# A change to a kernel

A Trainium2 kernel in raw Bass. Each change is traced through the code before it is run; then its result is given, and at the end why.

## The inputs

The reference program's inputs, by name, type and shape:

~~~text
x: float32 [4, 512, 512]
cond_2048: float32 [4, 512]
pos_BxS: int32 [4, 512]
mask_1x1xSxS_ff0: float32 [1, 1, 512, 512]
L0_cond_Wqkv: float32 [1536, 512]
L0_cond_q_bias: float32 [512]
L0_cond_v_bias: float32 [512]
L0_cond_scale_mul_log: float32 [1, 16, 1, 1]
L0_cond_Wproj: float32 [512, 512]
L0_cond_bproj: float32 [512]
L0_cond_Wada: float32 [3072, 512]
L0_cond_bada: float32 [3072]
L0_cond_Wfc1: float32 [2048, 512]
L0_cond_bfc1: float32 [2048]
L0_cond_Wfc2: float32 [512, 2048]
L0_cond_bfc2: float32 [512]
L1_cond_W_ada: float32 [1024, 512]
L1_cond_b_ada: float32 [1024]
L1_cond_Wq: float32 [512, 512]
L1_cond_Wkd: float32 [128, 512]
L1_cond_Wku: float32 [128, 128]
L1_cond_Wvu: float32 [128, 128]
L1_cond_Wo: float32 [512, 512]
L2_cond_ln1_w: float32 [512]
L2_cond_ln1_tw: float32 [512, 512]
L2_cond_ln2_w: float32 [512]
L2_cond_ln2_tw: float32 [512, 512]
L2_cond_Wq: float32 [512, 512]
L2_cond_Wk: float32 [64, 512]
L2_cond_Wv: float32 [64, 512]
L2_cond_Wo: float32 [512, 512]
L2_cond_Wg: float32 [2048, 512]
L2_cond_Wu: float32 [2048, 512]
L2_cond_Wd: float32 [512, 2048]
L3_cond_W1: float32 [8, 64, 256]
L3_cond_b1: float32 [8, 256]
L3_cond_W2: float32 [8, 256, 64]
L3_cond_b2: float32 [8, 64]
L3_cond_emb_W: float32 [512, 1024]
L3_cond_emb_b: float32 [1024]
L3_cond_ln_g: float32 [512]
L3_cond_ln_b: float32 [512]
L3_cond_out_W: float32 [512, 512]
L3_cond_out_b: float32 [512]
~~~

## The kernel

This version passes the check below. Parts that the changes do not touch are left out, as marked.

~~~python
from contextlib import ExitStack
import numpy as np
import concourse.bass as bass
from concourse import mybir
F32 = mybir.dt.float32
F32R = mybir.dt.float32r
I32 = mybir.dt.int32
ALU = mybir.AluOpType
ACT = mybir.ActivationFunctionType
AX = mybir.AxisListType
P = 128
B, T, C = 4, 512, 512
NT = T // P
# ... lines 14 to 21 left out
def f32(ap):
    return ap.bitcast(F32)
class Scope:
    def __init__(self, nc, ctx, tag):
        self.nc, self.ctx, self.tag, self.sems = nc, ctx, tag, []
    def sb(self, name, shape, dt=F32):
        return self.ctx.enter_context(self.nc.sbuf_tensor(f"{self.tag}_{name}", shape, dt))
    def ps(self, name, shape, dt=F32):
        return self.ctx.enter_context(self.nc.psum_tensor(f"{self.tag}_{name}", shape, dt))
    def sem(self, name):
        self.sems.append(self.ctx.enter_context(self.nc.semaphore(f"{self.tag}_{name}")))
        return self.sems[-1]
# ... lines 34 to 57 left out
def bcast_rows(ap, n=P):
    return bass.AP(ap.tensor, ap.offset, [[0, n]] + list(ap.ap))
# ... lines 60 to 66 left out
def modulation_bias(v, R, g, ps):
    raw = ps[:, 0:NK * B].rearrange("p (m b) -> p m b", b=B)
    bias = R.mb[:, g, :, None].to_broadcast([P, NK, B])
# ... lines 70 to 74 left out
def condition(nc, R, D):
    with ExitStack() as ctx:
        S = Scope(nc, ctx, "cond")
# ... lines 78 to 86 left out
        w_in = [S.sem(f"w_in{i}") for i in range(RING)]
        small_in, x_in, silu_done, mod_mm, gam_mm = (
            S.sem(n) for n in ("small_in", "x_in", "silu_done", "mod_mm", "gam_mm"))
        mod_read = S.sem("mod_read")
        id_zero, id_done, rows_done, rows_out, tabs = (
            S.sem(n) for n in ("id_zero", "id_done", "rows_done", "rows_out", "tabs"))
        with nc.Block() as block:
            @block.sync
            def _(sp):
# ... lines 96 to 107 left out
                sp.dma_start(D["gam_rows"].rearrange("g b c -> b g c"), grow[:]).then_inc(rows_out, 16)
# ... lines 109 to 111 left out
            def _(pool):
                pool.memset(R.ident[:], 0.0).then_inc(id_zero, 1)
# ... lines 114 to 139 left out
            def _(v):
# ... lines 141 to 148 left out
                for i in range(2):
                    v.wait_ge(gam_mm, i + 1)
                    v.tensor_tensor(grow[:, 2 * i], pg[i][0:B, :], arow[:, i], ALU.add).then_inc(rows_done, 1)
                    v.drain()
                    v.tensor_tensor(grow[:, 2 * i + 1], grow[:, 2 * i], brow[:, i], ALU.mult).then_inc(rows_done, 1)
# ... lines 154 to 159 left out
        self.tag, self.D, self.NG, self.nk, self.eps, self.rms = tag, D, NG, nk, eps, rms
# ... lines 161 to 163 left out
        self.width = (P, WIN, WIN, WIN) if self.local else tuple(P * c for c in chunks_by_tile)
# ... lines 165 to 168 left out
        self.U = NG * NT
        self.NO = 4 * D // P
# ... lines 171 to 178 left out
def attention(nc, R, D, L, scale_g, shift_g):
    U, NG, QW, KW, SW, NO = L.U, L.NG, L.QW, L.KW, L.SW, L.NO
    QKW = QW + KW
    QKV = QW + KW + L.VW
    HD = L.D
    NTILE = 4 * U
    LAG = 6
    AHEAD = 2 if L is L0 else 1
    NP = 8
# ... lines 188 to 192 left out
    GS = 4 * NT
    is0, is1, is2 = L is L0, L is L1, L is L2
# ... lines 195 to 198 left out
    with ExitStack() as ctx:
        S = Scope(nc, ctx, L.tag)
# ... lines 201 to 221 left out
        if not is0:
            kst = S.sb("kst", [P, NT, L.nks, SW], F32R)
        qT = S.sb("qT", [SW, 4, T], F32R)
        kT = S.sb("kT", [SW, 4 if is0 else 2 * L.nks, P + 3 * WIN if is1 else T], F32R)
        V = S.sb("V", [P, VS, NT, L.VW])
        prob = S.sb("prob", [P, NP, T])
        PT = S.sb("PT", [P, 4, T])
        oTh = S.sb("oTh", [P, NK, T], F32R)
        oTl = S.sb("oTl", [P, NK, T], F32R)
        st6 = S.sb("st6", [P, NT, 6])
        mv = S.sb("mv", [P, NT, 2])
        rs4 = S.sb("rs4", [P, 4, NT])
# ... lines 234 to 240 stand in the diff
        beat = S.sb("beat", [P, NP])
# ... lines 242 to 249 stand in the diff
            cosF = S.sb("cosF", [P, NTAB, HD])
            sinS = S.sb("sinS", [P, NTAB, HD])
            rot = S.sb("rot", [P, NT, QKW])
        if is1:
# ... lines 254 to 258 left out
            VF = S.sb("VF", [P, VS, 3, L.VW])
            wmod = S.sb("wmod", [P, 2, NK, C])
            shift = S.sb("shift", [P, NK, B])
            wmod_in = [S.sem(f"wmod_in{i}") for i in range(2)]
            mod_mm, mod_done = S.sem("mod_mm"), S.sem("mod_done")
            GROUPS = (L2_SCALE1, L2_SCALE2, L3_SCALE, L3_SHIFT)
        if is2:
# ... lines 266 to 268 left out
            half = HD // 2
            ang = prob[:, 0, :].rearrange("p (t h) -> p t h", h=half)
            trn = prob[:, 1, :].rearrange("p (t h) -> p t h", h=half)
            red = prob[:, 2, :].rearrange("p (t h) -> p t h", h=half)
            cosr = prob[:, 3, :].rearrange("p (t h) -> p t h", h=half)
        psS = [S.ps(f"psS{i}", [P, 512]) for i in range(NS)]
        psT = [S.ps(f"psT{i}", [P, 512]) for i in range(2)]
        psO = [S.ps(f"psO{i}", [P, 512]) for i in range(NO)]
        psA = [S.ps(f"psA{i}", [P, 512]) for i in range(2)]
        w_in = [S.sem("w_in0"), S.sem("w_in1")]
        w_hi, w_lo, small_in = (S.sem(n) for n in ("w_hi", "w_lo", "small_in"))
# ... lines 280 to 287 stand in the diff
        ck_mm, ckh_done, ckl_done, tab_dve, tab_act, v_mm, v_done = (
            S.sem(n) for n in ("ck_mm", "ckh_done", "ckl_done", "tab_dve", "tab_act", "v_mm", "v_done"))
        chunks = split_chunks(WCOLS)
        WQ = C if is1 else 640
        EARLY = -(-o_wo // WCH)
        STACK_AT = (9, 11, 13, 14) if is0 else (10, 12, 13, 14)
        usual = {2: 0, 4: 1, 6: 2, 9: 3}
        PROJ_AT = {(0, s): 2 * NT + t for s, t in usual.items()}
        PROJ_AT.update({(NG - 1, s): 2 * NT + t for s, t in usual.items()})
# ... lines 297 to 303 stand in the diff
            n = n % NTILE
            return NS - 2 if n == NTILE - 1 and NTILE % NS else n % NS
        def since(n):
            return next(d for d in range(1, NTILE) if s_bank(n - d) == s_bank(n))
        def w3(w, off, n, k):
            return w[:, off + k * n:off + (k + 1) * n]
# ... lines 310 to 315 stand in the diff
                    if g >= 0 and (more or hg + g < NG):
                        todo.append(("proj", hg + g, x))
                if is0 and (more or hg + 1 < NG) and s in V_AT:
                    todo.append(("v", hg + 1, V_AT.index(s)))
                if not is0 and more and hg == NG - 1:
                    if 0 <= s - PROJ0 < NT:
                        todo.append(("proj", NG, s - PROJ0))
                    if 0 <= s - PROJ0 - NT < 2:
                        todo.append(("kv", NG, s - PROJ0 - NT))
                    if is1 and s - PROJ0 - NT == 2:
                        todo.append(("far", NG, 0))
# ... lines 327 to 334 left out
            if hg < NG and (more or hg < NG - 1):
                if not is0 and s == GS - 5:
                    todo += [("k", hg + 1, i) for i in range(L.nks)]
                if s >= GS - 4:
                    todo.append(("q", hg + 1, s - (GS - 4)))
                    if is0:
                        todo.append(("k", hg + 1, s - (GS - 4)))
            return todo
        START = ([("norm", 0, t) for t in range(NT)] + [("proj", 0, t) for t in range(NT)]
                 + ([("ck", 0, 0)] if is1 else [])
                 + ([("v", 0, 0), ("v", 0, 1)] + [("proj", 1, t) for t in range(NT)] if is0 else
                    [("kv", 0, 0), ("kv", 0, 1)] + ([("far", 0, 0)] if is1 else []))
                 + ([] if is0 else [("k", 0, i) for i in range(L.nks)]))
        for j in range(4):
            START += [("q", 0, j), ("k", 0, j)] if is0 else [("q", 0, j)]
        def banked(first, more, last):
            n_, out = 0, []
            for n in range(NTILE + (OUT_AT[-1] + 2 if last else 0)):
                out.append([(job, (n_ + i) % 2) for i, job in enumerate(jobs(n, first, more))])
                n_ += len(out[-1])
            return out
        def steps(first, more):
            before = [] if first else [((kind, hg - NG, x), i) for (kind, hg, x), i in banked(first, True, False)[-1]]
            for n, todo in enumerate(banked(first, more, not more)):
                m = n - LAG
                yield n, todo, before, None if (first and m < 0) or m > NTILE + CL else m
                before = todo
        with nc.Block() as block:
            @block.sync
            def _(sp):
                if is0:
                    sp.dma_start(mask[:], D["attn_bias"].rearrange("(t p) k -> p t k", p=P)).then_inc(small_in, 16)
                    sp.dma_start(qb[:], bcast_rows(D["q_bias"])).then_inc(small_in, 16)
# ... lines 368 to 371 left out
                else:
                    sp.dma_start(pos[:], D["pos"]).then_inc(small_in, 16)
                    sp.dma_start(invf[:], bcast_rows(D["inv_freq"])).then_inc(small_in, 16)
                    sp.wait_ge(tab_dve, 3)
                for i, (o, n) in enumerate(chunks):
                    if i >= 2:
                        sp.wait_ge(w_lo, i - 1)
                    sp.dma_start(stage[:, i % 2, 0:n], D[L.tag + "_w"][:, o:o + n]).then_inc(w_in[i % 2], 16)
                if is1:
                    for n, g in enumerate(GROUPS):
                        if n >= 2:
                            sp.wait_ge(mod_mm, n - 1)
                        sp.dma_start(wmod[:, n % 2], D["wmod"][g]).then_inc(wmod_in[n % 2], 16)
                if is0:
# ... lines 386 to 393 stand in the diff
                def norm_transposes(bn, t, ps):
                    pe.wait_ge(xn_done, NT * bn + (t + 1))
                    for k in range(NK):
                        mm = pe.transpose(ps[:, k * P:(k + 1) * P], xn[:, t % XS, k * P:(k + 1) * P], R.ident[:])
# ... lines 398 to 411 left out
                def project(b, hg, t, ps):
                    pe.wait_ge(hT_done, NT * (b + hg // NG) + (t + 1))
                    if is0:
                        c0 = hg % NG * 384
# ... lines 416 to 436 left out
                def project_v(hg, i, ps):
                    c0 = hg % NG * 384 + 256
# ... lines 439 to 445 left out
                def out_projection(bo, t, ps):
                    pe.wait_ge(ol_done, NG * NO * (bo + 1))
# ... lines 448 to 454 left out
                def run(job, i, b, bn, bo):
                    kind, hg, x = job
                    g = b * NG + hg
                    for w in freed[i]:
                        pe.wait_ge(*w)
                    if kind == "norm":
                        norm_transposes(bn, x, psA[i])
                        freed[i] = [(hf_done, NT * bn + (x + 1))]
                    elif kind == "mod":
# ... lines 464 to 469 stand in the diff
                    elif kind == "proj":
                        project(b, hg, x, psA[i])
                        freed[i] = [(raw_done, NRAW * (g if is0 else bn) + (x + 1))]
                    elif kind == "v":
                        project_v(hg, x, psA[i])
                        freed[i] = [(v_done, 2 * g + (x + 1))]
                    elif kind == "kv":
                        project_kv(bn, x, psA[i])
                        freed[i] = [(raw_done, NRAW * bn + (NT + x + 1))]
                    elif kind == "far":
# ... lines 480 to 495 left out
                def scores(b, n, first):
# ... lines 497 to 499 left out
                    if qt == 0:
# ... lines 501 to 503 left out
                        elif j == 0:
                            pe.wait_ge(kT_done, L.nks * (g + 1))
                    if n >= since(n) or not first:
                        pe.wait_ge(min_done, b * NTILE + (n - since(n) + 1))
# ... lines 508 to 511 left out
                    elif is1:
# ... lines 513 to 516 left out
                        mm = pe.matmul(out, q, kT[:, hg % 2 * 2 + 1, 0:w], start=False, stop=True)
                    mm.then_inc(s_done, 1)
                def pT_copied(b, m):
                    u, j = divmod(m, 4)
                    return (pT_act, 3 * U * b + (3 * u + j + 1)) if j < 3 else (pT_dve, U * b + (u + 1))
# ... lines 522 to 528 stand in the diff
                        mm = pe.transpose(psT[m % 2][:, c * P:(c + 1) * P], prob[:, m % NP, k0:k0 + P], R.ident[:])
                    mm.then_inc(pT_mm, 1)
                def weigh(b, u, first):
                    hg, qt = divmod(u % U, NT)
                    pe.wait_ge(*pT_copied(b, 4 * u + 2))
                    pe.wait_ge(*pT_copied(b, 4 * u + 3))
# ... lines 535 to 542 stand in the diff
                            o, row = divmod(j * HD, P)
                            v0 = j * HD if L.nk == 4 else 0
                            if is1 and c == 1:
                                v, rows = VF[0:FAR, hg % VS, qt - 1, :], FAR
                            else:
                                v, rows = V[:, hg % VS, qt if is1 else c, v0:v0 + HD], P
                            mm = pe.matmul(psO[o][row:row + HD, qt * P:(qt + 1) * P],
                                           v, PT[0:rows, j, c * P:(c + 1) * P],
                                           start=(c == 0), stop=(c == nk - 1))
                    mm.then_inc(pv_done, 1)
                def batch(b, first, more):
                    q_k = [(qT_done, 4 * NG * b + 4), (kT_done, L.nks * (NG * b + 1))]
                    freed[0], freed[1] = q_k, q_k
                    for n, todo, _, m in steps(first, more):
                        if m is not None and m % 4 == CL and not (first and m == CL):
                            weigh(b, m // 4 - 1, first)
                        if n + AHEAD < NTILE:
                            scores(b, n + AHEAD, first)
                        elif more and n < NTILE:
                            scores(b + 1, n + AHEAD - NTILE, False)
                        if m is not None and m < NTILE:
                            transposes(b, m, first)
                        for job, i in todo:
                            run(job, i, b, b + 1, b - 1 if n < NTILE else b)
# ... lines 567 to 579 left out
            def _(act):
                def norm_evacuate(bn, t, ps):
                    act.wait_ge(lnT_done, NT * bn + (t + 1))
                    for k in range(NK):
                        bias = R.zero[:] if is2 else mod[:, 1, k:k + 1]
                        op = act.activation(xn[:, t % XS, k * P:(k + 1) * P], ps[:, k * P:(k + 1) * P], ACT.Identity,
                                            bias=bias, scale=mod[:, 0, k:k + 1])
                    op.then_inc(hf_done, 1)
                def raw_copy(b, hg, t, ps, start):
# ... lines 589 to 596 left out
                    if is0:
                        act.activation(raw[:, t, hg % 2, :], ps[:, 0:QKW], ACT.Copy).then_inc(raw_done, 1)
# ... lines 599 to 601 left out
                def kv_copy(b, hg, i, ps, start):
# ... lines 603 to 615 left out
                    act.activation(rawv[:, tt, :], src[:, :, VALL:2 * VALL], ACT.Copy).then_inc(raw_done, 1)
# ... lines 617 to 630 left out
                def v_copy(b, hg):
                    bn = b + (1 if hg == NG else 0)
                    act.wait_ge(raw_done, NRAW * (bn + 1))
                    c0 = hg % NG * HD if is1 else 0
                    if is1:
                        act.activation(VF[0:FAR, hg % VS], farv[0:FAR, :, c0:c0 + HD], ACT.Copy)
                    act.activation(V[:, hg % VS], rawv[:, :, c0:c0 + HD], ACT.Copy).then_inc(v_done, 1)
                def run(job, i, b, bn, start=False):
                    kind, hg, x = job
# ... lines 640 to 645 stand in the diff
                        act.activation(ckh[:], psA[i][:], ACT.Copy).then_inc(ckh_done, 1)
                    elif kind == "proj":
                        raw_copy(b, hg, x, psA[i], start)
                    elif kind == "v":
                        act.wait_ge(v_mm, 2 * g + (x + 1))
                        act.activation(V[:, hg % VS, 2 * x:2 * x + 2, :],
                                       psA[i][:, 0:2 * P].rearrange("p (t c) -> p t c", t=2),
                                       ACT.Copy).then_inc(v_done, 1)
                    elif kind == "kv":
                        kv_copy(b, hg, x, psA[i], start)
                    elif kind == "far":
                        act.wait_ge(proj_done, NRAW * (b + (1 if hg == NG else 0)) + NRAW)
                        act.activation(farv[0:FAR], psA[i][0:FAR, 0:3 * P].rearrange("p (q c) -> p q c", c=P),
                                       ACT.Copy).then_inc(raw_done, 1)
                    elif kind == "k":
                        slot = x if is0 else hg % 2 * L.nks + x
                        act.wait_ge(kT_mm, L.nks * g + (x + 1))
                        if is1:
                            k_copy(slot, psA[i]).then_inc(kT_done, 1)
                        else:
                            act.activation(kT[:, slot, :], psA[i][0:SW, :], ACT.Copy).then_inc(kT_done, 1)
                    elif kind == "q":
                        act.wait_ge(qT_mm, 4 * g + (x + 1))
                        act.activation(qT[:, x, :], psA[i][0:SW, :], ACT.Copy).then_inc(qT_done, 1)
                def exps(b, n):
                    w = L.width[n // 4 % NT]
                    act.wait_ge(min_done, b * NTILE + (n + 1))
                    src = prob[:, n % NP, :]
                    act.activation(prob[:, n % NP, 0:w], src[:, 0:w], ACT.Exp, bias=nmin[:, n % NP:n % NP + 1],
                                   scale=-1.0,
                                   accum_out=ssum[:, n % NP:n % NP + 1]).then_inc(exp_done, 1)
                def pT_copy(b, m, first):
                    u, j = divmod(m, 4)
                    w = P * L.parts[u % NT]
                    act.wait_ge(pT_mm, b * NTILE + (m + 1))
                    if not (first and u == 0):
# ... lines 682 to 692 stand in the diff
                        if copy and (m - CL) % 4 > 0:
                            pT_copy(b, m - CL, first)
                        if n < NTILE:
# ... lines 696 to 702 stand in the diff
                        if not is0 and n % GS == VCP and (n // GS < NG - 1 or more and n // GS == NG - 1):
                            v_copy(b, n // GS + 1)
                if is2:
                    sin3 = sinS[:, :, half:]
                    act.wait_ge(tab_dve, 1)
# ... lines 708 to 710 left out
                def split_hi(some):
                    for i in some:
                        o, n = chunks[i]
                        act.wait_ge(w_in[i % 2], 16 * (i // 2 + 1))
                        act.activation(wh[:, o:o + n], stage[:, i % 2, 0:n], ACT.Copy).then_inc(w_hi, 1)
# ... lines 716 to 729 left out
            def _(v):
# ... lines 731 to 749 left out
                def norm_rows(b, t):
# ... lines 751 to 753 left out
                    else:
                        v.tensor_scalar(xn[:, t % XS, :], R.X[:, b * NT + t, :], mv[:, t, 0:1], rs4[:, 1, t:t + 1],
                                        ALU.subtract, ALU.mult).then_inc(xn_done, 1)
# ... lines 757 to 766 left out
                def head_view(ap, c0, n):
                    return ap[:, :, c0:c0 + n * HD].rearrange("p t (j d) -> p t j d", d=HD)
                def of_group(hg):
                    return raw[:, :, hg % NR, :]
                def qk_squares(b, hg):
                    w_hg = hg % NG
                    v.wait_ge(raw_done, NT * (b * NG + hg + 1))
                    x = of_group(hg)
                    v.tensor_tensor(x[:, :, 0:QW], x[:, :, 0:QW],
                                    qb[:, None, w_hg * P:(w_hg + 1) * P].to_broadcast([P, NT, P]), ALU.add)
# ... lines 777 to 783 stand in the diff
                                    sq.rearrange("p t (j d) -> p t j d", d=HD), AX.X, ALU.add)
                    v.drain()
                    v.tensor_scalar_max(nrm[:, 0, :], nrm[:, 0, :], 1e-24)
                    v.drain()
                    rsqrt_guess(v, *qk_tiles)
                def qk_factors(hg):
                    rsqrt_newton(v, *qk_tiles)
                    w_hg = hg % NG
                    r4 = nrm[:, 1, :].rearrange("p (t j) -> p t j", j=8)
# ... lines 793 to 840 left out
                def stack_k(b, hg, start=False):
                    g = b * NG + hg
                    if not start:
                        v.wait_ge(kT_mm, L.nks * g)
# ... lines 845 to 853 left out
                def run(job, i, b, bn, bo):
                    kind, hg, x = job
                    g = b * NG + hg
                    if kind == "mod":
                        v.wait_ge(mod_mm, x + 1)
                        modulation_bias(v, R, GROUPS[x], psA[i]).then_inc(mod_done, 1)
                        if GROUPS[x] == L3_SHIFT:
                            gain, bias = (R.gb[:, n, :, None].to_broadcast([P, NK, B]) for n in range(2))
# ... lines 862 to 866 left out
                    elif kind == "ck":
# ... lines 868 to 872 left out
                        v.tensor_tensor(ckl[:], psA[i][:], f32(ckh[:]), ALU.subtract).then_inc(ckl_done, 1)
                    elif kind == "out":
                        residual(bo, x, psA[i])
                def minima(b, n, first):
                    qt = n // 4 % NT
                    w = L.width[qt]
                    v.wait_ge(s_done, b * NTILE + (n + 1))
                    if not (first and n < NP):
                        v.wait_ge(pT_mm, b * NTILE + (n - NP + 1))
                    other = mask[:, qt, 0:w] if L.masked else R.zero[:, 0:1].to_broadcast([P, w])
                    v.memset(beat[:, n % NP:n % NP + 1], 0.0)
# ... lines 884 to 893 stand in the diff
                    v.wait_ge(pT_mm, b * NTILE + (m + 1))
# ... lines 895 to 913 stand in the diff
                    else:
                        v.tensor_tensor(x, ps[:], x, ALU.add).then_inc(out_done, 1)
                def prepare(b, s, hg):
                    if is0:
# ... lines 918 to 928 left out
                    else:
                        first_half, second_half, cos, add = (6, 7, 8, 9) if hg == NG else (1, 3, 5, 7)
# ... lines 931 to 942 left out
                def batch(b, first, more):
                    for n, _, todo, m in steps(first, more):
                        hg, s = divmod(n, GS)
                        if m is not None and (m - CL) % 4 == 3 and m - CL < NTILE and not (first and m < CL):
                            pT_copy(b, m - CL, first)
# ... lines 948 to 954 stand in the diff
                            if 1 <= s - NORM0 + 6 <= NT:
                                norm_stats(b + 1, s - NORM0 + 5)
                            if s == NORM0 - 2:
                                norm_guess(b + 1)
                                rsqrt_newton(v, *rs_tiles)
                            if s == NORM0 - 1:
                                rsqrt_newton(v, *rs_tiles)
                                rsqrt_newton(v, *rs_tiles)
                            if s - NORM0 - 2 in NORM_T:
# ... lines 964 to 970 stand in the diff
                    v.drain()
                v.wait_ge(small_in, 16 * NSMALL)
                if is2:
                    rope_angles(v, pos, posf, invf, ang, trn, red, cosr, tab_dve)
# ... lines 975 to 1008 left out
                else:
# ... lines 1010 to 1014 left out
                    for i in range(L.nks):
# ... lines 1016 to 1019 left out
                        run(("k", 0, j), banks[("k", 0, j)], 0, 0, 0)
                batch(0, True, True)
                with v.Fori(1, B - 1) as b:
                    batch(b, False, True)
# ... lines 1024 to 1050 stand in the diff
    c1 = 6.28125
    c2 = float(np.float32(np.round((two_pi - c1) * 2 ** 21) / 2 ** 21))
    c3 = float(np.float32(two_pi - c1 - c2))
    rnd = 12582912.0
    pi = 3.1415925
# ... lines 1056 to 1058 left out
    v.tensor_tensor(ang, posf[:, :, None].to_broadcast([P, n, h]), invf[:, None, :].to_broadcast([P, n, h]), ALU.mult)
# ... lines 1060 to 1073 left out
def mlp(nc, R, D, tag, swiglu, eps, scale_g, shift_g):
    NM = 3 if swiglu else 2
    MW = NK * BLK
    MT = BLK // P
    NBLK = HID // BLK
    BODY = 2 * B
    with ExitStack() as ctx:
        S = Scope(nc, ctx, tag)
# ... lines 1082 to 1094 left out
        if not swiglu:
            b1c = S.sb("b1c", [P, 2 * MT])
            G = S.sb("G", [P, B, C])
            share = S.sb("share", [P, NT, C])
            bG = share
# ... lines 1100 to 1102 left out
            wmod_in, mod_mm = S.sem("wmod_in"), S.sem("mod_mm")
# ... lines 1104 to 1106 left out
        w_in = [S.sem(f"w_in{i}") for i in range(2)]
        w_hi, w_lo, small_in, xn_done, lnT_done, hf_done, hT_done, xg_done = (
            S.sem(n) for n in ("w_hi", "w_lo", "small_in", "xn_done", "lnT_done", "hf_done", "hT_done", "xg_done"))
        up_mm, act_done, hid_done, hh_done, hl_done, y_mm, y_read, x_done = (
            S.sem(n) for n in ("up_mm", "act_done", "hid_done", "hh_done", "hl_done", "y_mm", "y_read", "x_done"))
        def mat(w, par, i, k, n):
            return w[:, par, i, k * n:(k + 1) * n]
        with nc.Block() as block:
            @block.sync
            def _(sp):
                def load(blk, par):
                    sp.dma_start(stage[:, par], D[tag + "_w"][blk]).then_inc(w_in[par], 16)
                if not swiglu:
                    sp.dma_start(b1[:], D["b1"]).then_inc(small_in, 16)
                    for b in range(B):
                        sp.dma_start(G[:, b, :], bcast_rows(D["gam_rows"][2, b])).then_inc(small_in, 16)
                        sp.dma_start(bG[:, b, :], bcast_rows(D["gam_rows"][3, b])).then_inc(small_in, 16)
# ... lines 1124 to 1135 left out
            def _(pe):
# ... lines 1137 to 1144 left out
                def down(s0, s):
                    par, g = divmod(s, B)
                    pe.wait_ge(hl_done, s0 * MT + MT * (s + 1))
                    for t in range(NT):
                        if s > 0:
                            pe.wait_ge(y_read, s0 * NT + (NT * (s - 1) + t + 1))
# ... lines 1151 to 1156 left out
                def body(i, first=False):
                    s0 = i * BODY
# ... lines 1159 to 1173 left out
                def up(s0, s):
                    par, g = divmod(s, B)
                    for m in range(MT):
                        if s > 0:
                            pe.wait_ge(hid_done if swiglu else act_done, s0 * MT + (MT * (s - 1) + m + 1))
# ... lines 1179 to 1198 left out
            def _(act):
                def split_hi(par, m, count):
                    act.wait_ge(w_in[par], count)
                    act.activation(wh[:, par, m, :], stage[:, par, m, :], ACT.Copy).then_inc(w_hi, 1)
                for m in range(NM):
                    split_hi(0, m, 16)
                def norm_evacuate(b):
                    for k in range(NK):
# ... lines 1207 to 1209 left out
                        bias = R.zero[:] if swiglu else R.M[:, shift_g, k, b:b + 1]
# ... lines 1211 to 1216 left out
                def body(i, more, first=False):
# ... lines 1218 to 1221 left out
                    for s in range(BODY):
                        par, g = divmod(s, B)
                        for m in range(MT):
# ... lines 1225 to 1232 left out
                            else:
                                if n >= MT:
                                    act.wait_ge(hl_done, i * (BODY * MT) + (n - MT + 1))
                                act.activation(hid[:, m, :], psG[m][:], ACT.Gelu_apprx_tanh,
                                               bias=b1c[:, par * MT + m:par * MT + m + 1]
# ... lines 1238 to 1254 left out
            def _(v):
# ... lines 1256 to 1274 left out
                def norm_row(b, t):
# ... lines 1276 to 1281 left out
                    else:
                        v.tensor_scalar(xn[:, t, :], x, mv[:, n, 0:1], rs4[:, 1, n:n + 1],
                                        ALU.subtract, ALU.mult).then_inc(xn_done, 1)
# ... lines 1285 to 1299 left out
                def residual(i, s, first=False):
                    g = s % B
                    for t in range(NT):
                        v.wait_ge(y_mm, i * (BODY * NT) + (NT * s + t + 1))
                        if swiglu:
                            x = R.X[:, g * NT + t, :]
                            v.tensor_tensor(x, psY[t][:], x, ALU.add).then_inc(y_read, 1)
                        else:
                            if first and s == 0 and t == 0:
                                v.wait_ge(xg_done, 1)
                            if s > 0:
                                v.wait_ge(x_done, i * (BODY * NT) + (NT * (s - 1) + t + 1))
                            v.tensor_tensor(share[:, t, :], psY[t][:], G[:, g, :], ALU.mult).then_inc(y_read, 1)
                def body(i, more, first=False):
                    for s in range(BODY):
                        par, g = divmod(s, B)
                        for m in range(MT):
                            n = MT * s + m
                            v.wait_ge(act_done, i * (BODY * MT) + (n + 1))
                            if swiglu:
                                if n >= MT:
                                    v.wait_ge(hl_done, i * (BODY * MT) + (n - MT + 1))
                                v.tensor_tensor(hid[:, m, :], gate[:, m, :], psU[m][:],
                                                ALU.mult).then_inc(hid_done, 1)
# ... lines 1324 to 1344 left out
            def _(pool):
# ... lines 1346 to 1350 left out
                if not swiglu:
                    pool.wait_ge(small_in, 16 * (1 + 2 * B))
                    for n in range(B * NT):
# ... lines 1354 to 1358 left out
                        add = pool.tensor_tensor(x, x, bG[:, n // NT, :], ALU.add)
                    add.then_inc(xg_done, 1)
                    pool.drain()
                def add_share(i, s):
                    for t in range(NT):
                        pool.wait_ge(y_read, i * (BODY * NT) + (NT * s + t + 1))
                        x = R.X[:, (s % B) * NT + t, :]
                        pool.tensor_tensor(x, x, share[:, t, :], ALU.add).then_inc(x_done, 1)
# ... lines 1367 to 1379 left out
def experts(nc, R, D):
    E, LAT, FFN = 8, 64, 256
    MT = FFN // P
# ... lines 1383 to 1386 left out
    with ExitStack() as ctx:
        S = Scope(nc, ctx, "l3")
# ... lines 1389 to 1411 left out
        w_in = [S.sem(f"w_in{i}") for i in range(2)]
        w_hi, w_lo, small_in, xs_done, xT_mm, xT_done = (
            S.sem(n) for n in ("w_hi", "w_lo", "small_in", "xs_done", "xT_mm", "xT_done"))
        h_mm, h_done, hh_done, hl_pool, hl_dve, y_mm, yf_done, yf_mm, yn_done = (
            S.sem(n) for n in ("h_mm", "h_done", "hh_done", "hl_pool", "hl_dve", "y_mm", "yf_done", "yf_mm",
                               "yn_done"))
        yT_mm, z_done, zT_done, out_mm, xo_done, out_done, stored = (
            S.sem(n) for n in ("yT_mm", "z_done", "zT_done", "out_mm", "xo_done", "out_done", "stored"))
        chunks = split_chunks(WCOLS)
        with nc.Block() as block:
            @block.sync
            def _(sp):
                sp.dma_start(b1[:], D["l3_b1"]).then_inc(small_in, 16)
                sp.dma_start(b2[:], D["l3_b2"]).then_inc(small_in, 16)
                sp.dma_start(ob[:], bcast_rows(D["l3_ob"])).then_inc(small_in, 16)
# ... lines 1427 to 1430 left out
                for b in range(B):
                    sp.wait_ge(out_done, NT * (b + 1))
                    sp.dma_start(D["out"][b].rearrange("(t p) c -> p t c", p=P),
                                 R.X[:, NT * b:NT * b + NT, :]).then_inc(stored, 16)
                sp.wait_ge(stored, 16 * B)
            @block.tensor
            def _(pe):
# ... lines 1438 to 1453 left out
                def up(b, e):
                    pe.wait_ge(xT_done, b * E + (e + 1))
                    for m in range(MT):
# ... lines 1457 to 1459 left out
                        c0 = e * FFN + m * P
# ... lines 1461 to 1499 left out
                def batch(b, first):
                    turn[0] = 0
                    x_transposes(b)
                    up(b, 0)
                    for e in range(E):
                        if e + 1 < E:
                            up(b, e + 1)
                        down(b, e, first)
                        if e + 1 == HALF and not first:
                            finish(b - 1)
                        if e >= HALF and not first:
                            out_projection(b - 1, [e - HALF])
                    y_transposes(b)
                    ring.clear()
                    if not first:
                        pe.wait_ge(out_done, NT * b)
# ... lines 1516 to 1523 left out
            def _(act):
                turn = [0]
                for i, (o, n) in enumerate(chunks):
                    act.wait_ge(w_in[i % 2], 16 * (i // 2 + 1))
                    act.activation(wh[:, o:o + n], stage[:, i % 2, 0:n], ACT.Copy).then_inc(w_hi, 1)
                def hidden(b, e):
                    for m in range(MT):
# ... lines 1531 to 1534 left out
                        act.activation(hid[:, m, :], psH[m][:], ACT.Gelu, bias=b1[:, n:n + 1]).then_inc(h_done, 1)
                def finish(b):
                    for k in range(NK):
# ... lines 1538 to 1540 left out
                        act.activation(z[:, k % 2, :], psX[turn[0] % 2][:], ACT.Silu,
                                       bias=mod[:, 1, k:k + 1], scale=mod[:, 0, k:k + 1]).then_inc(z_done, 1)
                        turn[0] += 1
                def batch(b, first):
                    turn[0] = 0
                    for e in range(E):
                        act.wait_ge(xT_mm, b * E + (e + 1))
                        act.activation(xT[:, e, :], psX[turn[0] % 2][:], ACT.Copy).then_inc(xT_done, 1)
                        turn[0] += 1
                    hidden(b, 0)
                    for e in range(E):
                        if e + 1 < E:
                            hidden(b, e + 1)
                        if e + 1 == HALF and not first:
                            finish(b - 1)
                            turn[0] += NT
                        if e % 2 == 1:
                            k = e // 2
                            act.wait_ge(y_mm, b * E + (e + 1))
                            act.activation(yf[:, k, :], psY[k][:], ACT.Identity,
                                           bias=b2[:, k:k + 1]).then_inc(yf_done, 1)
# ... lines 1562 to 1568 left out
            def _(v):
# ... lines 1570 to 1592 left out
                def norm_y(b):
# ... lines 1594 to 1605 left out
                    for t in range(NT):
                        v.tensor_scalar(y[:, t, :], psY[t][:], mv[:, t, 0:1], rs4[:, 1, t:t + 1],
                                        ALU.subtract, ALU.mult).then_inc(yn_done, 1)
# ... lines 1609 to 1616 left out
                def residual(b, tiles):
                    v.wait_ge(xo_done, b + 1)
                    for t in tiles:
                        v.wait_ge(out_mm, NT * b + (t + 1))
                        x = R.X[:, bass.ds(b * NT + t, 1), :].rearrange("p o c -> p (o c)")
                        v.tensor_tensor(x, psX[turn[0] % 2][:], x, ALU.add).then_inc(out_done, 1)
                        turn[0] += 1
                def batch(b, first, last=False):
                    turn[0] = E
                    hidden_hi(b, 0, first)
                    for e in range(E):
                        if e + 1 < E:
                            hidden_hi(b, e + 1, first)
                        if e + 1 == HALF and not first:
                            finish(b - 1)
                        if e >= HALF and not first:
                            residual(b - 1, [e - HALF])
                        if e in (1, 2) and not last:
                            x_parts(b + 1, (0, 1) if e == 1 else (2, 3))
                    norm_y(b)
# ... lines 1637 to 1650 left out
            def _(pool):
                pool.wait_ge(small_in, 48)
                with pool.Fori(0, B) as b:
                    for e in range(E):
# ... lines 1655 to 1657 left out
                        if e == 1:
                            for t in range(NT):
                                x = R.X[:, bass.ds(b * NT + t, 1), :].rearrange("p o c -> p (o c)")
                                add = pool.tensor_tensor(x, x, ob[:], ALU.add)
                            add.then_inc(xo_done, 1)
def build(nc, D):
    with ExitStack() as ctx:
        R = Scope(nc, ctx, "res")
        R.X = R.sb("X", [P, B * NT, C])
        R.ident = R.sb("ident", [P, P])
        R.identr = R.sb("identr", [P, P], F32R)
        R.M = R.sb("M", [P, NMOD, NK, B])
        R.cT = R.sb("cT", [P, NK, B])
        R.sc = R.sb("sc", [P, NK, B])
        R.mb = R.sb("mb", [P, NMOD, NK])
        R.gb = R.sb("gb", [P, 2, NK])
        R.smB = R.sb("smB", [P, 16])
        R.vb = R.sb("vb", [P, NK])
        R.zero = R.sb("zero", [P, 1])
# ... lines 1677 to 1752 left out
def kernel(**inputs):
# ... lines 1754 to 1757 left out
    D = {k[3:]: nc.dram_tensor(k, v.shape, mybir.dt.from_np(v.dtype), kind="ExternalInput").ap()
         for k, v in arrays.items()}
    D["gam_rows"] = nc.dram_tensor("gam_rows", (4, B, C), F32, kind="Internal").ap()
    D["out"] = nc.dram_tensor("out", (B, T, C), F32, kind="ExternalOutput").ap()
# ... lines 1762 to 1764 left out
~~~

## The check

Each version is built for the chip and then run in the instruction-level simulator with its race detector on. The run must end, and the outputs must be finite and agree with the reference within bounds. A version can fail by a data race, a semaphore race, a deadlock, NaN or inf, wrong values, a read of memory that it has not written, or a refusal by the build. The simulator fills memory that was never written with NaN and refuses most reads of bytes that still belong to an earlier tile.

## Change 1, to the kernel above

~~~diff
--- before.py
+++ after.py
@@ -234,7 +234,8 @@
         mod = S.sb("mod", [P, 2, NK])
         nmin = S.sb("nmin", [P, NP])
         ssum = S.sb("ssum", [P, NP])
-        rinv = S.sb("rinv", [P, NP])
+        rinv = S.sb("rinv", [P, 2, NO, P])
+        rT = S.sb("rT", [P, NO, T])
         stage = prob[:, 0:8].rearrange("p s t -> p (s t)").rearrange("p (r w) -> p r w", w=WCH)
         if L.masked:
             mask = S.sb("mask", [P, NT, L.width[-1]])
@@ -242,8 +243,7 @@
         if is0:
             qb = S.sb("qb", [P, C])
             G = S.sb("G", [P, C])
-            bG = S.sb("bG", [P, C])
-            nrm = S.sb("nrm", [P, 4, 4 * 8])
+            nrm = S.sb("nrm", [P, 3, 4 * 8])
             sq = xn[:].rearrange("p r c -> p (r c)").rearrange("p (t w) -> p t w", w=QKW)
         if L.rope:
             NTAB = NT if is1 else B * NT
@@ -280,8 +280,9 @@
         xn_done, lnT_done, hf_done, hT_done = (S.sem(n) for n in ("xn_done", "lnT_done", "hf_done", "hT_done"))
         proj_done, raw_done, st_done, kst_done = (S.sem(n) for n in ("proj_done", "raw_done", "st_done", "kst_done"))
         qT_mm, kT_mm, qT_done, kT_done = (S.sem(n) for n in ("qT_mm", "kT_mm", "qT_done", "kT_done"))
-        s_done, min_done, exp_done, rinv_done, p_done = (
-            S.sem(n) for n in ("s_done", "min_done", "exp_done", "rinv_done", "p_done"))
+        s_done, min_done, exp_done, rinv_done = (
+            S.sem(n) for n in ("s_done", "min_done", "exp_done", "rinv_done"))
+        rT_mm, rT_done, on_done = (S.sem(n) for n in ("rT_mm", "rT_done", "on_done"))
         pT_mm, pT_act, pT_dve, pv_done, oh_done, ol_done = (
             S.sem(n) for n in ("pT_mm", "pT_act", "pT_dve", "pv_done", "oh_done", "ol_done"))
         out_mm, out_done, g_in, xg_done = (S.sem(n) for n in ("out_mm", "out_done", "g_in", "xg_done"))
@@ -297,7 +298,8 @@
         PROJ_AT.update({(NG - 2, 10): 2 * NT, (NG - 2, 11): 2 * NT + 1, (NG - 1, 0): NT + 2, (NG - 1, 1): NT + 3})
         V_AT = (7, 8)
         MOD_AT = (21, 22, 36, 37)
-        OUT_AT = (9, 10, 11, 20) if is0 else (12, 13, 14, 15)
+        OUT_AT = (10, 11, 19, 21) if is0 else (12, 13, 14, 15)
+        RT_AT = {9: (0, 0), 2: (-1, 1)}
         NRAW = NT if is0 else NT + 3 if is1 else NT + 2
         NSMALL = 3 if is1 else 2
         def s_bank(n):
@@ -310,6 +312,8 @@
         def jobs(n, first, more):
             hg, s = divmod(n, GS)
             todo = []
+            if s in RT_AT and n <= NTILE + 2 and not (first and n == 2):
+                todo.append(("rT", hg + RT_AT[s][0], RT_AT[s][1]))
             if hg < NG:
                 if is0:
                     g, x = divmod(PROJ_AT.get((hg if hg >= NG - 2 else 0, s), -1), NT)
@@ -386,8 +390,9 @@
                     for b in range(B):
                         if b > 0:
                             sp.wait_ge(out_done, NT * b)
+                        sp.dma_start(G[:], bcast_rows(D["gam_rows"][1, b])).then_inc(g_in, 16)
+                        sp.wait_ge(xg_done, b + 1)
                         sp.dma_start(G[:], bcast_rows(D["gam_rows"][0, b])).then_inc(g_in, 16)
-                        sp.dma_start(bG[:], bcast_rows(D["gam_rows"][1, b])).then_inc(g_in, 16)
             @block.tensor
             def _(pe):
                 freed = {0: [], 1: []}
@@ -464,6 +469,14 @@
                         pe.wait_ge(wmod_in[x % 2], 16 * (x // 2 + 1))
                         modulation_products(pe, R, GROUPS[x], wmod[:, x % 2], psA[i]).then_inc(mod_mm, 1)
                         freed[i] = [(mod_done, x + 1)]
+                    elif kind == "rT":
+                        pe.wait_ge(rinv_done, 2 * g + x + 1)
+                        for o in range(NO):
+                            for t in range(2):
+                                c0 = (2 * o + t) * P
+                                mm = pe.transpose(psA[i][:, c0:c0 + P], rinv[:, t, o, :], R.ident[:])
+                        mm.then_inc(rT_mm, 1)
+                        freed[i] = [(rT_done, 2 * g + (x + 1))]
                     elif kind == "ck":
                         latent(bn, psA[i])
                         freed[i] = [(ckl_done, bn + 1)]
@@ -522,7 +535,7 @@
                 def transposes(b, m, first):
                     if not (first and m < 2):
                         pe.wait_ge(*pT_copied(b, m - 2))
-                    pe.wait_ge(p_done, b * NTILE + (m + 1))
+                    pe.wait_ge(exp_done, b * NTILE + (m + 1))
                     qt = m // 4 % NT
                     for c in range(L.parts[qt]):
                         k0 = (FAR if qt and c == 0 else 0) if is1 else c * P
@@ -535,8 +548,7 @@
                     if qt == 0:
                         pe.wait_ge(v_done, (b * NG + (u // NT + 1)) * (2 if is0 else 1))
                     if qt == 0 and not (first and u == 0):
-                        pe.wait_ge(oh_done, b * NG * NO + u // NT * NO)
-                        pe.wait_ge(ol_done, b * NG * NO + u // NT * NO)
+                        pe.wait_ge(on_done, b * NG * NO + u // NT * NO)
                     nk = L.parts[qt]
                     for c in range(nk):
                         for j in range(4):
@@ -640,6 +652,13 @@
                     g = b * NG + hg
                     if kind == "norm":
                         norm_evacuate(bn, x, psA[i])
+                    elif kind == "rT":
+                        act.wait_ge(rT_mm, 2 * g + (x + 1))
+                        if x == 0:
+                            act.wait_ge(ol_done, NO * g)
+                        act.activation(rT[:, :, x * 2 * P:(x + 1) * 2 * P],
+                                       psA[i][:, 0:NO * 2 * P].rearrange("p (o q) -> p o q", o=NO),
+                                       ACT.Copy).then_inc(rT_done, 1)
                     elif kind == "ck":
                         act.wait_ge(ck_mm, bn + 1)
                         far_copy(farh, psA[i])
@@ -682,11 +701,11 @@
                         act.wait_ge(pv_done, b * U + u)
                     act.activation(PT[:, j, 0:w], psT[m % 2][:, 0:w], ACT.Copy).then_inc(pT_act, 1)
                 def o_copy(b, hg):
-                    act.wait_ge(pv_done, b * U + (hg + 1) * NT)
                     for o in range(NO):
                         k = hg % NG * NO + o
+                        act.wait_ge(on_done, b * NG * NO + (hg * NO + o + 1))
                         bias = R.vb[:, k:k + 1] if is0 else R.zero[:]
-                        act.activation(oTh[:, k, :], psO[o][:], ACT.Identity, bias=bias).then_inc(oh_done, 1)
+                        act.activation(oTh[:, k, :], rT[:, o, :], ACT.Identity, bias=bias).then_inc(oh_done, 1)
                 def batch(b, first, more):
                     for n, _, todo, m in steps(first, more):
                         copy = m is not None and (m - CL) % 4 < 3 and m - CL < NTILE and not (first and m < CL)
@@ -696,7 +715,7 @@
                             exps(b, n)
                         if copy and (m - CL) % 4 == 0:
                             pT_copy(b, m - CL, first)
-                        if n % GS == LAG + 1 and n <= NTILE + LAG + 1 and not (first and n == LAG + 1):
+                        if n % GS == LAG + 2 and n <= NTILE + LAG + 2 and not (first and n == LAG + 2):
                             o_copy(b, n // GS - 1)
                         for job, i in todo:
                             run(job, i, b, b + 1)
@@ -777,7 +796,7 @@
                     v.drain()
                     v.tensor_tensor(sq, x, x, ALU.mult)
                 if is0:
-                    qk_tiles = (nrm[:, 1, :], nrm[:, 0, :], nrm[:, 2, :], nrm[:, 3, :].bitcast(I32))
+                    qk_tiles = (nrm[:, 1, :], nrm[:, 0, :], nrm[:, 2, :], nrm[:, 2, :].bitcast(I32))
                 def qk_norms():
                     v.drain()
                     v.tensor_reduce(nrm[:, 0, :].rearrange("p (t j) -> p t j", j=8),
@@ -884,10 +903,16 @@
                     v.tensor_tensor_reduce(prob[:, n % NP, 0:w], psS[s_bank(n)][:, 0:w], other,
                                            -L.scale, BIG, ALU.add, ALU.min,
                                            nmin[:, n % NP:n % NP + 1]).then_inc(min_done, 1)
-                def inverse_sums(b, u):
+                def inverse_sums(b, u, first):
                     v.wait_ge(exp_done, b * NTILE + (4 * u + 4))
                     s0 = 4 * u % NP
-                    v.reciprocal(rinv[:, s0:s0 + 4], ssum[:, s0:s0 + 4]).then_inc(rinv_done, 1)
+                    if u % 2 == 0 and not (first and u < 2):
+                        v.wait_ge(rT_mm, b * 2 * NG + u // 2)
+                    sums = ssum[:, s0:s0 + 4].rearrange("p (o j) -> p o j", o=NO)[:, :, :, None]
+                    inv = v.reciprocal(rinv[:, u % 2].rearrange("p o (j d) -> p o j d", d=HD),
+                                       sums.to_broadcast([P, NO, 4 // NO, HD]))
+                    if u % 2 == 1:
+                        inv.then_inc(rinv_done, 1)
                 def pT_copy(b, m, first):
                     u, j = divmod(m, 4)
                     w = P * L.parts[u % NT]
@@ -895,19 +920,24 @@
                     if not (first and u == 0):
                         v.wait_ge(pv_done, b * U + u)
                     v.tensor_copy(PT[:, j, 0:w], psT[m % 2][:, 0:w]).then_inc(pT_dve, 1)
+                def o_scale(b, hg):
+                    v.wait_ge(pv_done, b * U + (hg + 1) * NT)
+                    v.wait_ge(rT_done, 2 * (b * NG + hg + 1))
+                    for o in range(NO):
+                        v.tensor_tensor(rT[:, o, :], psO[o][:], rT[:, o, :], ALU.mult).then_inc(on_done, 1)
                 def o_rest(b, hg):
                     for o in range(NO):
                         k = hg % NG * NO + o
                         v.wait_ge(oh_done, b * NG * NO + (hg * NO + o + 1))
                         bias = R.vb[:, k:k + 1] if is0 else R.zero[:]
-                        v.scalar_tensor_tensor(oTl[:, k, :], psO[o][:], bias, f32(oTh[:, k, :]), ALU.add,
+                        v.scalar_tensor_tensor(oTl[:, k, :], rT[:, o, :], bias, f32(oTh[:, k, :]), ALU.add,
                                                ALU.subtract).then_inc(ol_done, 1)
                 def residual(bo, t, ps):
                     v.wait_ge(out_mm, NT * bo + (t + 1))
                     x = R.X[:, bo * NT + t, :]
                     if is0:
                         if t == 0:
-                            v.wait_ge(xg_done, bo + 1)
+                            v.wait_ge(g_in, 32 * (bo + 1))
                         v.tensor_tensor(xn[:, t % XS, :], ps[:], G[:], ALU.mult)
                         v.drain()
                         v.tensor_tensor(x, x, xn[:, t % XS, :], ALU.add).then_inc(out_done, 1)
@@ -948,7 +978,7 @@
                         if n < NTILE:
                             minima(b, n, first)
                         if n % 4 == 0 and n <= NTILE and not (first and n == 0):
-                            inverse_sums(b, n // 4 - 1)
+                            inverse_sums(b, n // 4 - 1, first)
                         if hg < NG and (more or hg < NG - 1):
                             prepare(b, s, hg + 1)
                         if more and hg == NG - 2:
@@ -964,7 +994,9 @@
                                 norm_split(b + 1, NORM_T.index(s - NORM0 - 2))
                             if s - NORM0 + 1 in NORM_T:
                                 norm_rows(b + 1, NORM_T.index(s - NORM0 + 1))
-                        if s == LAG + 2 and n <= NTILE + LAG + 2 and not (first and n == LAG + 2):
+                        if s == LAG + 1 and n <= NTILE + LAG + 1 and not (first and n == LAG + 1):
+                            o_scale(b, hg - 1)
+                        if s == LAG + 3 and n <= NTILE + LAG + 3 and not (first and n == LAG + 3):
                             o_rest(b, hg - 1)
                         for job, i in todo:
                             run(job, i, b, b + 1, b - 1 if n <= NTILE else b)
@@ -1024,27 +1056,14 @@
                 batch(B - 1, False, False)
             @block.gpsimd
             def _(pool):
-                def batch(b):
-                    for u in range(U):
-                        pool.wait_ge(rinv_done, b * U + (u + 1))
-                        w = L.width[u % NT]
-                        for j in range(4):
-                            s = (4 * u + j) % NP
-                            x, r = prob[:, s, 0:w], rinv[:, s:s + 1]
-                            if j == 0:
-                                op = pool.tensor_tensor(x, x, r.to_broadcast([P, w]), ALU.mult)
-                            else:
-                                op = pool.tensor_scalar(x, x, r, 1.0, ALU.mult, ALU.mult)
-                            op.then_inc(p_done, 1)
-                        if is0 and u >= U - 4:
-                            if u == U - 4:
-                                pool.wait_ge(g_in, 32 * (b + 1))
-                            x = R.X[:, b * NT + (u - (U - 4)), :]
-                            add = pool.tensor_tensor(x, x, bG[:], ALU.add)
-                            if u == U - 1:
-                                add.then_inc(xg_done, 1)
-                with pool.Fori(0, B) as b:
-                    batch(b)
+                if is0:
+                    with pool.Fori(0, B) as b:
+                        pool.wait_ge(rinv_done, 2 * (b * NG + NG - 1))
+                        pool.wait_ge(g_in, 32 * b + 16)
+                        for t in range(NT):
+                            x = R.X[:, bass.ds(b * NT + t, 1), :].rearrange("p o c -> p (o c)")
+                            add = pool.tensor_tensor(x, x, G[:], ALU.add)
+                        add.then_inc(xg_done, 1)
         S.close()
 def rope_angles(v, pos, posf, invf, ang, trn, red, cosr, done):
     two_pi = 2.0 * np.pi
~~~

### Trace

1. Hunks in order.
- `rinv` grows from [P, NP] to [P, 2, NO, P]; `rT` [P, NO, T] is new.
- `bG` goes; `nrm` goes from 4 to 3 rows.
- `p_done` goes; `rT_mm`, `rT_done`, `on_done` arrive.
- `OUT_AT` for is0 becomes (10, 11, 19, 21); `RT_AT` adds jobs at s=9 and s=2.
- sync: `G` takes gam row 1, then after `xg_done` row 0.
- tensor: an "rT" job into psA; transposes wait `exp_done`; `weigh` waits `on_done`.
- scalar: "rT" evacuation; `o_copy` reads rT, one step later.
- vector: third and fourth qk tiles alias; broadcast reciprocal; `o_scale` at LAG+1, `o_rest` at LAG+3; residual waits `g_in`.
- gpsimd: the probability scaling goes; only the is0 X addition stays.

2. Algebra and layout. Is the factor placed on the right head and query? psO puts head j at `divmod(j * HD, P)`, query at `qt * P`. With HD=32, NO=1 and j=3 sits at rows 96..127. `rinv[:, u % 2]` is viewed "p o (j d)", and ssum slots s0..s0+3 as "(o j)", so j=3 fills columns 96..127 and transposes to rows 96..127. With NO=2 and HD=64, j=2 falls to o=1, row 0, on both sides. The transpose column is (2o+t)P, at most 384..511, inside one 2 KiB bank. The evacuation view "(o q)" with q=2P sends it to rT column x*256+t*128, which is qt*128 for qt=2x+t. The bias is added after scaling, as when the probabilities were normalised. The values match.

3. rinv production. `inverse_sums` runs at n=4(u+1). For first: u=0 at n=4, u=1 at n=8 increments `rinv_done` to 1. The PE job (rT,0,0) at n=9 waits 2*0+0+1=1. u=3 at n=16 gives 2; job (rT,0,1) at n=18 waits 2. In a later batch, n=0 gives u=-1: u%2=1, s0=4, `exp_done` wait b*64, increment to b*8 for NG=4; the job at n=2 has hg=-1, g=b*4-1 and waits 8b. The last batch has n=NTILE, u=15, and the job at NTILE+2 is admitted by `n <= NTILE + 2`; s=9 there is excluded. The increment sits on the odd unit only. VectorE's queue is strict FIFO, and the even unit is an earlier instruction there.

4. rinv overwrite. u=2 at n=12 waits `rT_mm` 1, given by the PE job at step 9. u=4 at n=20 waits 2, from step 18. The odd unit is covered by the preceding even unit's wait. Could step 12 deadlock? PE step 9 needs scores 11 (minima of step 9 or earlier) and transposes(3), needing `exp_done` 4. Neither needs vector step 12.

5. ssum reuse: exp of n+8 needs `min_done`, whose minima is issued at step 4u+8 on vector, after the reciprocal at 4u+4. The slot is safe.

6. prob without the gpsimd pass. Exp writes slot n%8 and increments `exp_done`; PE waits `exp_done` m+1; minima waits `pT_mm` n-8+1 before overwriting. No reader remains that waits for `p_done`; every printed use is removed.

7. rT buffer. The scalar job copies run one step after PE, since scalar and vector iterate `before`: x=0 at step 10, x=1 at step 3. x=0 waits `ol_done` NO*g. For g=1: `o_rest` of group 0 ran at vector step s=9, giving NO. Thus columns 0..255 are free; x=1 follows the same wait and needs no other. `o_scale` at s=7 waits `rT_done` 2(g+1), both halves. It multiplies in place, `on_done` releases `o_copy`, whose `oh_done` releases `o_rest`. That chain also makes the vector read of its own result safe. One PSUM input and one SBUF input are legal on VectorE.

8. psO reuse. Readers are now only `o_scale`. `weigh` of the next group's qt=0 waits `on_done` b*NG*NO + hg*NO. The count matches, so no engine meets PE in that bank.

9. Does moving the `pv_done` wait onto vector hang it? The weigh of the last unit is at PE step 6+CL; CL is on a left-out line. With CL=1 it is first in PE step 7 and needs vector's pT copy of step 6. With CL=2 the copy is in vector step 7 and stands before `o_scale`; PE's scores in step 7 need minima no later than 7, also before it. A larger CL would already have blocked the old scalar wait at step 7, because transposes need scalar copies of a later step. No cycle.

10. psA banks. "rT" sets freed to (rT_done, 2g+x+1), matched by the scalar increment. Each batch starts with freed = q_k; its last two jobs are q/k ones, as none of the new jobs fall at s=15. At PE step 10 the bank of rT may be wanted; scalar step 10 copies after `ol_done`, from vector step 9, from `oh_done`, scalar step 8. This closes.

11. Out projection. It waits `ol_done` NG*NO*(bo+1), reached at vector n=9; the first out is at 10. oTh of group 0 is rewritten at scalar n=24, after `on_done`, after `pv_done` of a weigh at PE n≥22, queued after the out at 21. MATMULs complete in order, so the reads are over. oTl follows at 25.

12. G. For b: row 1 lands, g_in=32b+16; gpsimd adds to X; `xg_done` b+1; row 0 lands, g_in=32b+32; residual t=0 waits that. The next row 1 waits `out_done` NT*(b+1), behind the residual's last read. The two DMAs on `g_in` are never in flight together. gpsimd's `rinv_done` wait 2(b*NG+NG-1) is late in batch b, after its norm reads of X in batch b-1 or the start. The four adds carry one increment, on the last; each works the same 16 partitions per core, and completion needs all eight cores.

13. Residual scratch. It writes `xn[:, t % XS]`, which `sq` aliases. Vector steps go from 10, 11, 12, 21 to 11, 12, 20, 22. Steps 20 and 22 are new (s=4 and 6). Where `prepare` writes and reduces sq is left out, so a clobber cannot be shown or excluded.

14. nrm. Guess and Newton bodies are left out; aliasing their float and integer scratch is harmless if the integer one is dead before Newton. Printed lines use rows 0 and 1 otherwise.

15. Space. is0: rinv +992, rT +2048, bG -2048, nrm -128, net +864 bytes per partition. NO=2 would add about 6 KiB. The total cannot be formed because the weight buffers are left out.

16. Weighing. No printed line yields a fault. The residual doubts are the hidden `prepare` schedule against sq, the scratch alias and space. The riskiest new access is the scalar write of rT under `o_rest`'s read, closed by `act.wait_ge(ol_done, NO * g)`. The forecast is a pass.

Verdict before the run: it passes the check (chance of passing: 77 in 100).

### Result

The version failed with a data race.

~~~text
PsumBankConflict: PSUM bank conflict (core 0): Activation READ(l0a_psA0) and the earlier PE WRITE(l0a_psA0) both use PSUM bank 6, partitions 0-31, and nothing orders them: the earlier instruction is PE instruction #1328 and engine Activation is only synchronized with PE instructions through #1324.
Prior Instruction I-1921 :  PE Matmult out=[dt.float32r@l0a_psA0_set+384:[[512, 96], [1, 128]]] in=[dt.float32r@res_identr_set:[[128, 128], [1, 128]], dt.float32r@l0a_stack_set+1440:[[1536, 128], [1, 96]]] start_tensor_calc=True stop_tensor_calc=True is_transpose=True tile_size=(128, 128) tile_position=(0, 0)  update:S[l0a_kT_mm]++1
Current Instruction I-5837 : ACT Activation wait:S[l0a_qT_mm]>=R[Activation_tmp_5834] out=[dt.float32r@l0a_qT_set+1536:[[2048, 96], [1, 512]]] in=[dt.float32@l0a_psA0_set:[[512, 96], [1, 512]], 0, 1, 0] func=ActivationFunctionType.Copy  update:S[l0a_qT_done]++1
~~~

## Trying a fix

The scalar read of psA0 that fills `qT` at offset 1536 (`("q", …, 3)`) waits `qT_mm`, but the earlier psA0 write, PE #1328, increments `kT_mm`: it is the k transpose, and PE is known only through #1324. The two engines disagree on the bank. At a batch's first step `before` comes from `banked(first, True, False)[-1]` with `first` False, while batch 0's jobs were placed with `first` True. The new `not (first and n == 2)` drops one rT job there, so every later job of batch 0 takes the other bank. One `Fori` body must serve after batch 0 and after batch 1, so the last-step banks must agree. Starting batch 0's count at 1 supplies this for all layers; changing `before` alone could not.

~~~diff
--- before.py
+++ after.py
@@ -353,5 +353,5 @@
             START += [("q", 0, j), ("k", 0, j)] if is0 else [("q", 0, j)]
         def banked(first, more, last):
-            n_, out = 0, []
+            n_, out = int(first), []
             for n in range(NTILE + (OUT_AT[-1] + 2 if last else 0)):
                 out.append([(job, (n_ + i) % 2) for i, job in enumerate(jobs(n, first, more))])
~~~

From step 3 the extra one stands in for the missing rT job, so batch 0 ends with the banks that `before` assumes. Batch 0 may start on bank 1 because `freed` guards both banks with the completed q and k counts. The kernel before the change likely skipped only even numbers of jobs in batch 0. No space or semaphore count changes. Hidden risks remain: the residual scratch against `sq`, the aliased `nrm` rows, and later layers not reached before. Chance of passing: 83 in 100.

The patched version passed the check.

The pass confirms the mismatch and cures it: batch 0's last step now uses the banks that later batches recompute. No wait is added and no part of the change is lost. "every later job of batch 0 takes the other bank" is true against a batch 0 that keeps the rT job, but too wide against a later batch: there only the last step is shown, while skipped out jobs, on left-out lines, likely flip banks back in between. The forecast's even number of skipped jobs was a guess that fits the pass. The patched version was not run on a chip.

## Why change 1 failed

A bank picked by a job's place in the batch, `(n_ + i) % 2`, is safe across a batch edge only if the delayed reader recomputes the bank that the writer took. Here the reader always counts a later batch, so both kinds of batch must end on the same parity. In the layer of the message, with NG=4, the `RT_AT` jobs within `NTILE` steps number seven in the first batch and eight in a later one. Before the change the two parities were equal, which protected the delayed readers.

A chip is harmed too: q would be copied from the k bank, and the Trainium skill's page "PSUM — Partial Sum Buffer" says a TensorE write and a ScalarE read on one bank and quadrant at the same time raise an error (not run).

The trace in hindsight. Step 10 went wrong. It noted that the batch's "last two jobs are q/k ones" and matched the semaphores of `freed`, but never computed which bank those jobs get on each side. Step 7 quoted the `before` mechanism and checked only its one-step delay. Both took it for granted that PE's bank and the reader's bank agree across the batch edge.

Three printed lines allowed the check: `not (first and n == 2)`, `(job, (n_ + i) % 2)`, and the `before` line. Left-out lines hide the full job counts, but the banks in the message put both counts at even before the change. `OUT_AT` changed only positions there, not the number of jobs.

The `sq` schedule that step 13 left open, the aliasing of step 14 and the space of step 15 were not the fault. The patched version keeps those lines and passes.

To carry over. When a change adds jobs to a list whose position picks one of two buffers, and skips one of them in the first round, count the jobs' parity for each kind of round. Then compare the writer's buffer with the one the delayed reader recomputes at the round's edge.
